# Reordered GpSimd tile loop of the FFN phase: query padding first, then coefficients, the second-RMS scale and residual one tile later, and the output-bias add last

A Trainium2 kernel in raw Bass, reviewed for correctness before it was run.

## The reference

~~~python
import numpy as np
import jax
import jax.numpy as jnp
def _softmax(x, axis=-1):
    return jax.nn.softmax(x, axis=axis)
def _gelu(x):
    return jax.nn.gelu(x, approximate=True)
def _silu(x):
    return jax.nn.silu(x)
def _sigmoid(x):
    return jax.nn.sigmoid(x)
def _layernorm(x, axis=-1, eps=1e-05):
    m = jnp.mean(x, axis=axis, keepdims=True)
    v = jnp.var(x, axis=axis, keepdims=True)
    return (x - m) / jnp.sqrt(v + eps)
def _scatter_add(tgt, idx, src, axis=0):
    return tgt.at[idx].add(src)
def _segment_sum(src, seg, n):
    return jax.ops.segment_sum(src, seg, n)
kernel_name = 'mk_early_fusion_d1_tok_img1024_r4_64d3b9'
def setup_inputs(seed: int=0):
    np.random.seed(seed)
    _w = jnp.asarray
    def _rec_inputs():
        import jax
        import jax.numpy as jnp
        _rk = jax.random.key(seed)
        x = -0.000125008 + 0.999885 * jax.random.normal(jax.random.fold_in(_rk, 1), (8, 512, 256, 4), jnp.float32)
        txt = -8.03667e-05 + 0.656214 * jax.random.normal(jax.random.fold_in(_rk, 2), (8, 77, 256), jnp.float32)
        return (x, txt)
    x, txt = _rec_inputs()
    def _L0_tok_setup():
        import jax, jax.numpy as jnp
        import numpy as np
        key = jax.random.key(seed)
        k1, k2, k3 = jax.random.split(key, 3)
        B, H, I, O, Dp1 = (4, 512, 256, 256, 4)
        x = jax.random.normal(k1, (B, H, I, Dp1), dtype=jnp.float32)
        weight = 0.1 * jax.random.normal(k2, (O, Dp1), dtype=jnp.float32)
        weighted_sum = 0.1 * jax.random.normal(k3, (O, I), dtype=jnp.float32)
        return {'x': x, 'weight': weight, 'weighted_sum': weighted_sum}
    _L0_tok_all = _L0_tok_setup()
    _L0_tok_in = {k: v for k, v in _L0_tok_all.items() if k in ('weight', 'weighted_sum')}
    del _L0_tok_all
    def _L0_attn_setup():
        import jax, jax.numpy as jnp
        import numpy as np
        import math
        DIM = 256
        NUM_HEADS = 16
        HEAD_DIM = DIM // NUM_HEADS
        LOGIT_SCALE_MAX = math.log(1.0 / 0.01)
        EPS = 1e-12
        def _l2_normalize(t):
            n = jnp.sqrt(jnp.sum(t * t, axis=-1, keepdims=True))
            return t / jnp.maximum(n, EPS)
        key = jax.random.key(seed)
        ks = jax.random.split(key, 4)
        L, N, C = (256, 8, DIM)
        scale = HEAD_DIM ** (-0.5)
        x = jax.random.normal(ks[0], (L, N, C), dtype=jnp.float32)
        in_proj_weight = jax.random.normal(ks[1], (3 * C, C), dtype=jnp.float32) * scale
        in_proj_bias = jnp.zeros((3 * C,), dtype=jnp.float32)
        logit_scale = jnp.full((NUM_HEADS, 1, 1), math.log(10.0), dtype=jnp.float32)
        head_scale = jnp.ones((NUM_HEADS, 1, 1), dtype=jnp.float32)
        out_w = jax.random.normal(ks[2], (C, C), dtype=jnp.float32) * C ** (-0.5)
        out_b = jax.random.normal(ks[3], (C,), dtype=jnp.float32) * 0.01
        return {'x': x, 'in_proj_weight': in_proj_weight, 'in_proj_bias': in_proj_bias, 'logit_scale': logit_scale, 'head_scale': head_scale, 'out_w': out_w, 'out_b': out_b}
    _L0_attn_all = _L0_attn_setup()
    _L0_attn_in = {k: v for k, v in _L0_attn_all.items() if k in ('in_proj_weight', 'in_proj_bias', 'logit_scale', 'head_scale', 'out_w', 'out_b')}
    del _L0_attn_all
    def _L0_ffn_setup():
        import jax, jax.numpy as jnp
        import numpy as np
        D = 256
        H = 16
        HD = D // H
        L = 64
        E = 8
        B, T = (4, 512)
        EPS = 1e-06
        def _glorot(k, shape):
            fan_in, fan_out = (shape[-2], shape[-1])
            lim = np.sqrt(6.0 / (fan_in + fan_out)).astype(np.float32)
            return jax.random.uniform(k, shape, jnp.float32, -lim, lim)
        def _rmsnorm(x, gamma):
            return gamma * x * jax.lax.rsqrt(jnp.mean(x * x, axis=-1, keepdims=True) + EPS)
        key = jax.random.key(seed)
        ks = jax.random.split(key, 8)
        return {'x': jax.random.normal(ks[0], (B, T, D), jnp.float32), 'gamma1': jnp.ones((D,), jnp.float32), 'Wq': _glorot(ks[1], (D, D)), 'bq': jnp.zeros((D,), jnp.float32), 'Wdown': _glorot(ks[2], (D, L)), 'bdown': jnp.zeros((L,), jnp.float32), 'Wup': _glorot(ks[3], (L, 2 * D)), 'bup': jnp.zeros((2 * D,), jnp.float32), 'Wo': _glorot(ks[4], (D, D)), 'bo': jnp.zeros((D,), jnp.float32), 'gamma2': jnp.ones((D,), jnp.float32), 'Wg': _glorot(ks[5], (D, E)), 'bg': jnp.zeros((E,), jnp.float32), 'We': _glorot(ks[6], (E, D, D))}
    _L0_ffn_all = _L0_ffn_setup()
    _L0_ffn_in = {k: v for k, v in _L0_ffn_all.items() if k in ('gamma1', 'Wq', 'bq', 'Wdown', 'bdown', 'Wup', 'bup', 'Wo', 'bo', 'gamma2', 'Wg', 'bg', 'We')}
    del _L0_ffn_all
    return {'x': x, 'txt': txt, 'L0_tok_weight': _L0_tok_in['weight'], 'L0_tok_weighted_sum': _L0_tok_in['weighted_sum'], 'L0_attn_in_proj_weight': _L0_attn_in['in_proj_weight'], 'L0_attn_in_proj_bias': _L0_attn_in['in_proj_bias'], 'L0_attn_logit_scale': _L0_attn_in['logit_scale'], 'L0_attn_head_scale': _L0_attn_in['head_scale'], 'L0_attn_out_w': _L0_attn_in['out_w'], 'L0_attn_out_b': _L0_attn_in['out_b'], 'L0_ffn_gamma1': _L0_ffn_in['gamma1'], 'L0_ffn_Wq': _L0_ffn_in['Wq'], 'L0_ffn_bq': _L0_ffn_in['bq'], 'L0_ffn_Wdown': _L0_ffn_in['Wdown'], 'L0_ffn_bdown': _L0_ffn_in['bdown'], 'L0_ffn_Wup': _L0_ffn_in['Wup'], 'L0_ffn_bup': _L0_ffn_in['bup'], 'L0_ffn_Wo': _L0_ffn_in['Wo'], 'L0_ffn_bo': _L0_ffn_in['bo'], 'L0_ffn_gamma2': _L0_ffn_in['gamma2'], 'L0_ffn_Wg': _L0_ffn_in['Wg'], 'L0_ffn_bg': _L0_ffn_in['bg'], 'L0_ffn_We': _L0_ffn_in['We']}
def reference(x, txt, L0_tok_weight, L0_tok_weighted_sum, L0_attn_in_proj_weight, L0_attn_in_proj_bias, L0_attn_logit_scale, L0_attn_head_scale, L0_attn_out_w, L0_attn_out_b, L0_ffn_gamma1, L0_ffn_Wq, L0_ffn_bq, L0_ffn_Wdown, L0_ffn_bdown, L0_ffn_Wup, L0_ffn_bup, L0_ffn_Wo, L0_ffn_bo, L0_ffn_gamma2, L0_ffn_Wg, L0_ffn_bg, L0_ffn_We):
    import jax
    import jax.numpy as jnp
    def _L0_tok_ref(x, weight, weighted_sum):
        import jax, jax.numpy as jnp
        import numpy as np
        return jnp.einsum('bhid,oi,od->bho', x, weighted_sum, weight)
    def _L0_attn_ref(x, in_proj_weight, in_proj_bias, logit_scale, head_scale, out_w, out_b):
        import jax, jax.numpy as jnp
        import numpy as np
        import math
        DIM = 256
        NUM_HEADS = 16
        HEAD_DIM = DIM // NUM_HEADS
        LOGIT_SCALE_MAX = math.log(1.0 / 0.01)
        EPS = 1e-12
        def _l2_normalize(t):
            n = jnp.sqrt(jnp.sum(t * t, axis=-1, keepdims=True))
            return t / jnp.maximum(n, EPS)
        L, N, C = x.shape
        H, hd = (NUM_HEADS, HEAD_DIM)
        qkv = x @ in_proj_weight.T + in_proj_bias
        q, k, v = jnp.split(qkv, 3, axis=-1)
        def to_heads(t):
            return t.reshape(L, N, H, hd).transpose(1, 2, 0, 3)
        q, k, v = (to_heads(q), to_heads(k), to_heads(v))
        ls = jnp.exp(jnp.minimum(logit_scale, LOGIT_SCALE_MAX))
        attn = jnp.einsum('nhld,nhmd->nhlm', _l2_normalize(q), _l2_normalize(k)) * ls
        attn = jax.nn.softmax(attn, axis=-1)
        o = jnp.einsum('nhlm,nhmd->nhld', attn, v)
        o = o * head_scale
        o = o.transpose(2, 0, 1, 3).reshape(L, N, C)
        return o @ out_w.T + out_b
    def _L0_ffn_ref(x, gamma1, Wq, bq, Wdown, bdown, Wup, bup, Wo, bo, gamma2, Wg, bg, We):
        import jax, jax.numpy as jnp
        import numpy as np
        D = 256
        H = 16
        HD = D // H
        L = 64
        E = 8
        B, T = (4, 512)
        EPS = 1e-06
        def _glorot(k, shape):
            fan_in, fan_out = (shape[-2], shape[-1])
            lim = np.sqrt(6.0 / (fan_in + fan_out)).astype(np.float32)
            return jax.random.uniform(k, shape, jnp.float32, -lim, lim)
        def _rmsnorm(x, gamma):
            return gamma * x * jax.lax.rsqrt(jnp.mean(x * x, axis=-1, keepdims=True) + EPS)
        b, t = (x.shape[0], x.shape[1])
        h = _rmsnorm(x, gamma1)
        q = (h @ Wq + bq).reshape(b, t, H, HD)
        kv = ((h @ Wdown + bdown) @ Wup + bup).reshape(b, t, H, 2 * HD)
        k, v = jnp.split(kv, 2, axis=-1)
        att = jnp.einsum('bthd,btgd->bthg', q, k) / np.sqrt(HD).astype(np.float32)
        att = jax.nn.softmax(att, axis=-1)
        out = jnp.einsum('bthg,btgd->bthd', att, v).reshape(b, t, D)
        x = x + (out @ Wo + bo)
        h2 = _rmsnorm(x, gamma2)
        gate = jax.nn.softmax(h2 @ Wg + bg, axis=-1)
        combined = jnp.einsum('btd,edf,bte->btf', h2, We, gate)
        return x + combined
    h = _L0_tok_ref(x, L0_tok_weight, L0_tok_weighted_sum)
    h = jnp.concatenate([h, txt], axis=1)
    h = h + _L0_attn_ref(_layernorm(h, axis=-1), L0_attn_in_proj_weight, L0_attn_in_proj_bias, L0_attn_logit_scale, L0_attn_head_scale, L0_attn_out_w, L0_attn_out_b)
    h = h + _L0_ffn_ref(_layernorm(h, axis=-1), L0_ffn_gamma1, L0_ffn_Wq, L0_ffn_bq, L0_ffn_Wdown, L0_ffn_bdown, L0_ffn_Wup, L0_ffn_bup, L0_ffn_Wo, L0_ffn_bo, L0_ffn_gamma2, L0_ffn_Wg, L0_ffn_bg, L0_ffn_We)
    return h
_drawn_inputs = setup_inputs
def setup_inputs(seed=0):
    import zlib
    import numpy as np
    out = dict(_drawn_inputs(seed))
    spreads = {'L0_attn_in_proj_bias': (0.0, 0.1),
     'L0_attn_logit_scale': (2.3025851249694824, 0.2),
     'L0_attn_head_scale': (1.0, 0.2),
     'L0_ffn_gamma1': (1.0, 0.6),
     'L0_ffn_bq': (0.0, 0.8),
     'L0_ffn_bdown': (0.0, 0.8),
     'L0_ffn_bup': (0.0, 0.694),
     'L0_ffn_bo': (0.0, 0.277),
     'L0_ffn_gamma2': (1.0, 0.2),
     'L0_ffn_bg': (0.0, 0.8)}
    factors = {'L0_attn_out_b': 8.0}
    for name, (base, spread) in spreads.items():
        noise = np.random.default_rng([zlib.crc32(name.encode()), seed]).standard_normal(out[name].shape)
        drawn = base * np.exp(spread * noise) if base else spread * noise
        out[name] = jnp.asarray(drawn.astype(out[name].dtype))
    for name, factor in factors.items():
        out[name] = (out[name] * factor).astype(out[name].dtype)
    return out
~~~

## The kernel before

This version passed the check below.

Parts that the change does not touch are left out, as marked.

~~~python
import concourse.bass as bass
from concourse import mybir
from contextlib import ExitStack
F32 = mybir.dt.float32
BF16 = mybir.dt.bfloat16
F16 = mybir.dt.float16
U32 = mybir.dt.uint32
I32 = mybir.dt.int32
ALU = mybir.AluOpType
ACT = mybir.ActivationFunctionType
AX = mybir.AxisListType
P = 128
B = 8
N_IMG, N_TXT = 512, 77
D = 256
KC = D // P
H, HD = 16, 16
FX = D * 4
XC = FX // P
IMG_TILES = N_IMG * B // P
TOKENS = (N_IMG + N_TXT) * B
TILES = -(-TOKENS // P)
TAIL = TOKENS - (TILES - 1) * P
LAT = 64
E = 8
BIG = float(2 ** 120)
RSQRT_MAGIC = 0x5F3759DF
LN_EPS, RMS_EPS = 1e-5, 1e-6
MEAN, RS, NM, RR = range(4)
XB = 4
AHEAD = 4
WS = 256.0
NBIAS = 3 * D + D + D + D + E
BC = -(-NBIAS // P)
def wait(eng, sem, value):
    if not isinstance(value, int) or value > 0:
        eng.wait_ge(sem, value)
def settle(eng, sem):
    eng.wait_ge(sem, 1)
def tiles_in_order(eng, body, back, ahead, unroll=2, last_ahead=None):
    first = -(-(back + 1) // unroll) * unroll
    turns = (TILES - (last_ahead or ahead) - first) // unroll
# ... lines 43 to 51 left out
def build(nc, x, txt, ws_rep, w_rep, in_w, logit, head, out_w, g1, wq, wd, bd, wu, bu, bv, bo, bq,
          wo, g2, wg, we, biases, bscale_c, ident_c, amask_c, fmask_c, out):
    with ExitStack() as ctx, ExitStack() as phase1:
        def sb(name, shape, dt=F32, stack=ctx):
            return stack.enter_context(nc.sbuf_tensor(name, shape, dt))
        def halves(name, shape):
            return sb(name + "_h", shape, F16), sb(name + "_l", shape, F16)
        def sem(name):
            return ctx.enter_context(nc.semaphore(name))
# ... lines 61 to 125 left out
        bank = [ctx.enter_context(nc.psum_tensor(f"bank{n}", [P, 512], F32)) for n in range(8)]
        def product(dst, a_h, a_l, b_h, b_l, chunks, start=True, stop=True):
            for c in range(chunks):
                nc.tensor.matmul(dst, a_h(c), b_h(c), start=start and c == 0, stop=False)
                nc.tensor.matmul(dst, a_h(c), b_l(c), start=False, stop=False)
                last = nc.tensor.matmul(dst, a_l(c), b_h(c), start=False, stop=stop and c == chunks - 1)
            return last
        def rows_times(dst, t_h, t_l, w_h, w_l, bias=None):
            last = product(dst, lambda c: t_h[:, c, :], lambda c: t_l[:, c, :], w_h, w_l, KC, stop=bias is None)
            if bias is not None:
                last = nc.tensor.matmul(dst, ones3[:, :], brow[:, bias], start=False, stop=True)
            return last
        w_in, b_in, tokw_in, c_in, txt_in, txt_zero = (sem(n) for n in ("w_in", "b_in", "tokw_in", "c_in", "txt_in", "txt_zero"))
        x_in = [sem(f"x_in{b}") for b in range(XB)]
        tokw_f, tokw_hi, tokw_ready = sem("tokw_f"), sem("tokw_hi"), sem("tokw_ready")
        ls_min, bv_ready = sem("ls_min"), sem("bv_ready")
        parts_ready, brow_in = sem("parts_ready"), sem("brow_in")
        consts_ready, link1, w_steps = sem("consts_ready"), sem("link1"), sem("w_steps")
        front_done, back_done = sem("front_done"), sem("back_done")
        hi_ready, lo_ready = sem("hi_ready"), sem("lo_ready")
# ... lines 146 to 149 left out
        lots = []
        def coefficients(pool, lo, hi, need):
            lots.append(lo)
            n = len(lots)
            pool.wait_ge(cf_ready, need)
            mean, rs, nm = (cf_all[:, lo:hi, k:k + 1].squeeze(2) for k in (MEAN, RS, NM))
            nc.gpsimd.tensor_tensor(rs, rs, ln_eps[:, :].to_broadcast([P, hi - lo]), ALU.add)
            nc.gpsimd.tensor_scalar(nm, mean, -1.0, None, ALU.mult).then_inc(veps_ready, 1)
            pool.wait_ge(veps_ready, n)
            nc.gpsimd.tensor_tensor(rs, rs, neghalf[:, lo:hi], ALU.pow).then_inc(rs_ready, 1)
            pool.wait_ge(rs_ready, n)
            nc.gpsimd.tensor_tensor(nm, nm, rs, ALU.mult).then_inc(nm_ready, 1)
            pool.wait_ge(nm_ready, n)
        with nc.Block() as block:
            @block.sync
            def _(sp):
# ... lines 166 to 171 left out
                with sp.Fori(1, IMG_TILES // XB) as g:
                    for b in range(XB):
                        sp.wait_ge(back_done, (g - 1) * XB + b + 1)
                        sp.dma_start(xbuf[b][:, :], x[bass.ds(g * (XB * P) + b * P, P), :]).then_inc(x_in[b], 16)
                sp.wait_ge(parts_ready, 3)
                for k in range(3):
# ... lines 178 to 180 left out
            def _(act):
                for c in range(XC):
                    if c % 2 == 0:
                        act.dma_start(tokw[:, c:c + 2, :], ws_rep[:, c:c + 2, :]).then_inc(tokw_in, 16)
                    if c == 0:
                        act.dma_start(tokd[:, :], w_rep).then_inc(tokw_in, 16)
                act.wait_ge(consts_ready, 1)
                nc.scalar.activation(warm[:, :], ln_eps[:, :], ACT.Copy)
                def high(i, p):
# ... lines 190 to 200 left out
                act.wait_ge(txt_zero, 1)
                act.dma_start(h_all[:, IMG_TILES:TILES - 1, :],
                              txt[0:full * P, :].rearrange("(n p) f -> p n f", p=P)).then_inc(txt_in, 16)
                act.dma_start(h_all[0:TAIL, TILES - 1, :], txt[full * P:full * P + TAIL, :]).then_inc(txt_in, 16)
                for dst, src in ((bv_s[:, :], bv), (bo_s[:, :], bo.unsqueeze(0).to_broadcast([P, D])),
                                 (bq_s[:, :], bq.unsqueeze(0).to_broadcast([P, D])), (bias_f[:, :], biases), (bias_s[:, :], bscale_c), (ls[:, :], logit.unsqueeze(0).to_broadcast([P, H]))):
                    act.dma_start(dst, src).then_inc(b_in, 16)
# ... lines 208 to 233 left out
            def _(pool):
                nc.gpsimd.memset(h_all[96:128, TILES - 1, :], 0.0).then_inc(txt_zero, 1)
                pool.wait_ge(txt_zero, 1)
                nc.gpsimd.memset(neghalf[:, :], -0.5)
                nc.gpsimd.memset(onehalf[:, :], 1.5)
                nc.gpsimd.memset(ln_eps[:, :], LN_EPS)
                nc.gpsimd.memset(rms_eps[:, :], RMS_EPS)
                nc.gpsimd.memset(one_s[:, :], 1.0)
                nc.gpsimd.memset(ones3[:, :], 1.0)
# ... lines 243 to 249 left out
                for p in range(2):
                    nc.gpsimd.memset(v48[p][:, :, 33:48], 0.0)
                    last = nc.gpsimd.memset(v48[p][:, :, 32:33], 1.0)
                last.then_inc(consts_ready, 1)
                pool.wait_ge(consts_ready, 1)
                nc.gpsimd.memset(lat[LAT:LAT + 1, :], 1.0).then_inc(consts_ready, 1)
                pool.wait_ge(consts_ready, 2)
                pool.wait_ge(b_in, 16 * 6)
                wide = bv_s[:, :].unsqueeze(2).to_broadcast([P, KC, P])
# ... lines 259 to 280 left out
                nc.gpsimd.tensor_copy(am[:, :], am_f[:, :])
                nc.gpsimd.tensor_copy(fm[:, :], fm_f[:, :]).then_inc(consts_ready, 1)
                coefficients(pool, IMG_TILES, TILES, txt_tiles + XB)
                coefficients(pool, 0, early, txt_tiles + early)
            @block.vector
            def _(dve):
# ... lines 287 to 304 left out
                def stats_kept(n, at, unscale, taken, together):
                    settle(dve, tokw_ready)
                    dve.wait_ge(taken, n)
                    nc.vector.bn_aggr(mv[:, :], st[:, :]).then_inc(together, 1)
                    dve.wait_ge(together, n)
                    nc.vector.tensor_tensor(at, mv[:, :], unscale[:, :], ALU.mult).then_inc(cf_ready, 1)
                def take(i, p):
                    dve.wait_ge(mix_done, i + 1)
                    stats(bank[4 + p][:, 0:D], st_ready)
                    nc.vector.tensor_scalar(h_all[:, bass.ds(i, 1), :].squeeze(1), bank[4 + p][:, 0:D], 1.0 / WS, None,
                                            ALU.mult).then_inc(h_ready, 1)
                    stats_kept(i + 1, cf_all[:, bass.ds(i, 1), 0:2].squeeze(1), mixed_mv, st_ready, mv_ready)
                def text(n):
                    stats(h_all[:, IMG_TILES + n, :], st_txt)
                    stats_kept(n + 1, cf_all[:, IMG_TILES + n, 0:2], plain_mv, st_txt, mv_txt)
                for b in range(XB):
                    if b >= 2:
                        low(b, b % 2)
                    if b:
                        take(b - 1, (b - 1) % 2)
                        if b == 1:
                            dve.wait_ge(txt_in, 32)
                            dve.wait_ge(consts_ready, 2)
                        for n in (range(b - 1, b) if b < XB - 1 else range(b - 1, txt_tiles)):
                            text(n)
# ... lines 330 to 401 left out
        ms2 = sb("ms2", [P, 1])
        x1 = sb("x1", [P, D])
        x1b = sb("x1b", [P, D])
        hn = sb("hn", [P, D])
        hn_h, hn_l = halves("hn_t", [P, KC, P])
        fq_t = sb("fq_t", [P, 32, H])
        kv_t = sb("kv_t", [P, H, 32])
        of = sb("of", [P, H, 32])
        x2 = sb("x2", [P, D])
        hx2 = [sb(f"hx2_{p}", [P, D]) for p in range(2)]
        junk = sb("junk", [P, D])
        ss2 = sb("ss2", [P, 1])
        t2 = sb("t2", [P, 1])
        r2 = sb("r2", [P, 1])
        h2 = sb("h2", [P, D])
        h2_t = [halves(f"h2_t{p}", [P, KC, P]) for p in range(2)]
# ... lines 418 to 433 left out
        p_mv, p_var, p_rs, p_ms, p_mse, p_rms, p_rr, p_all = (
            sem(n) for n in ("p_mv", "p_var", "p_rs", "p_ms", "p_mse", "p_rms", "p_rr", "p_all"))
        def ffn_coefficients(pool, j):
            at = bass.ds(j, 1)
            nc.gpsimd.tensor_copy(mv3[:, :], cf_all[:, at, 0:2].squeeze(1)).then_inc(p_mv, 1)
            pool.wait_ge(p_mv, j + 1)
            nc.gpsimd.tensor_tensor(vtmp[:, :], mv3[:, 1:2], ln_eps[:, :], ALU.add).then_inc(p_var, 1)
            wait(pool, p_all, j)
            pool.wait_ge(p_var, j + 1)
            nc.gpsimd.tensor_tensor(cf[:, RS:RS + 1], vtmp[:, :], neghalf[:, 0:1], ALU.pow).then_inc(p_rs, 1)
            settle(pool, consts_ready)
            pool.wait_ge(p_rs, j + 1)
            nc.gpsimd.tensor_scalar(ms[:, :], mv3[:, 1:2], cf[:, RS:RS + 1], cf[:, RS:RS + 1], ALU.mult, ALU.mult)
# ... lines 447 to 449 left out
            pool.wait_ge(p_ms, j + 1)
            nc.gpsimd.tensor_tensor(mse[:, :], ms[:, :], rms_eps[:, :], ALU.add).then_inc(p_mse, 1)
            pool.wait_ge(p_mse, j + 1)
            nc.gpsimd.tensor_tensor(ms2[:, :], mse[:, :], neghalf[:, 0:1], ALU.pow).then_inc(p_rms, 1)
            pool.wait_ge(p_rms, j + 1)
            nc.gpsimd.tensor_tensor(cf[:, RR:RR + 1], ms2[:, :], cf[:, RS:RS + 1], ALU.mult).then_inc(p_rr, 1)
            settle(pool, consts_ready)
            pool.wait_ge(p_rr, j + 1)
            nc.gpsimd.tensor_copy(cf_all[:, at, :], cf[:, :].unsqueeze(1)).then_inc(p_all, 1)
        with nc.Block() as block:
            @block.tensor
            def _(pe):
                def sums(i, p, half):
                    if not real(i, -1):
                        return
                    if half == 0:
                        settle(pe, c_in)
                        pe.wait_ge(a_prt, i)
                        pe.wait_ge(a_v, i)
# ... lines 469 to 475 left out
                def scores(pairs):
                    for pair in pairs:
                        for j in range(4):
                            q = slice(32 * j, 32 * j + 32)
                            last = nc.tensor.matmul(b_s[q, pair * 64:pair * 64 + 64], q_t[q, pair, :], k_t[q, pair, :],
                                                    start=False, stop=True, skip_group_check=True)
                    return last
                def body(i, p):
                    if real(i, 0):
                        pe.wait_ge(a_qkt, i + 1)
# ... lines 486 to 491 left out
                    if real(i, -2):
                        pe.wait_ge(a_onl, i - 1)
                        wait(pe, a_h, i - 2)
                        if isinstance(i, int) and i == 2:
                            pe.wait_ge(bvec_ready, 1)
                        rows_times(b_out[:, 0:D], on_h, on_l, lambda c: outw_h[:, c, :], lambda c: outw_l[:, c, :]).then_inc(a_out, 1)
# ... lines 498 to 521 left out
                rows_times(b_out[:, 0:D], bv_h, bv_l, lambda c: outw_h[:, c, :], lambda c: outw_l[:, c, :],
                           slice(3 * D, 4 * D)).then_inc(bvec_ps, 1)
                tiles_in_order(pe, body, 2, 3, 3)
            @block.scalar
            def _(act):
                nc.scalar.activation(ls[:, :], ls[:, :], ACT.Exp).then_inc(ls_ready, 1)
                def body(i, p):
                    if real(i, 3):
                        settle(act, tokw_ready)
                        wait(act, a_xnps, i + 3)
                        at = bass.ds(i + 3, 1)
                        nc.scalar.activation(xn[:, :], h_all[:, at, :].squeeze(1), ACT.Identity,
                                             bias=cf_all[:, at, NM:NM + 1].squeeze(1),
                                             scale=cf_all[:, at, RS:RS + 1].squeeze(1)).then_inc(a_xn, 1)
                    if real(i, 0):
                        act.wait_ge(a_sub, i + 1)
# ... lines 538 to 553 left out
                    if real(i, 2):
                        act.wait_ge(a_vm, i + 3)
                        wait(act, a_av, i)
                        nc.scalar.activation(vaug[(p + 2) % 3][:, :, 0:HD], b_v[:, 0:D], ACT.Copy, scale=1.0 / WS).then_inc(a_v, 1)
                tiles_in_order(act, body, 2, 3, 3)
            @block.vector
            def _(dve):
# ... lines 561 to 563 left out
                nc.vector.tensor_scalar(bvec[:, :], b_out[:, 0:D], 1.0 / WS, None, ALU.mult).then_inc(bvec_ready, 1)
                def body(i, p):
                    if real(i, 0):
                        dve.wait_ge(a_s, i + 1)
                        nc.vector.tensor_reduce(smax[:, :], s3, AX.X, ALU.max).then_inc(a_max, 1)
                    if real(i, -2):
                        settle(dve, tokw_ready)
                        dve.wait_ge(a_out, i - 1)
                        dve.wait_ge(p_bias, i - 1)
                        hi = h_all[:, bass.ds(i - 2, 1), :].squeeze(1)
                        nc.vector.scalar_tensor_tensor(out=hi, in0=b_out[:, 0:D], scalar=1.0 / WS, in1=hi,
                                                       op0=ALU.mult, op1=ALU.add).then_inc(a_h, 1)
                    if real(i, 0):
                        dve.wait_ge(a_max, i + 1)
# ... lines 578 to 580 left out
                    if real(i, -2):
                        settle(dve, tokw_ready)
                        dve.wait_ge(a_h, i - 1)
                        nc.vector.bn_stats(st[:, :], hi).then_inc(a_st, 1)
                        settle(dve, tokw_ready)
                        dve.wait_ge(a_st, i - 1)
                        nc.vector.bn_aggr(mv[:, :], st[:, :]).then_inc(a_mv, 1)
# ... lines 588 to 590 left out
                    if real(i, -2):
                        settle(dve, tokw_ready)
                        dve.wait_ge(a_mv, i - 1)
                        nc.vector.tensor_copy(cf_all[:, bass.ds(i - 2, 1), 0:2].squeeze(1), mv[:, :]).then_inc(a_keep, 1)
                    if real(i, 1):
                        dve.wait_ge(p_rn, i + 2)
                        if isinstance(i, int) and i == -1:
                            dve.wait_ge(ls_ready, 1)
                        nc.vector.tensor_tensor(rn[:, 0:H], rn[:, 0:H], ls[:, :], ALU.mult).then_inc(a_lsq, 1)
# ... lines 600 to 618 left out
                    if real(i, 2):
                        dve.wait_ge(a_sq, i + 3)
                        nc.vector.tensor_reduce(ss[:, :], sq[:, :, :], AX.X, ALU.add).then_inc(a_ss, 1)
                        dve.wait_ge(a_ss, i + 3)
                        nc.vector.tensor_scalar(half_ss[:, :], ss[:, :], 1e-24, 0.5, ALU.max, ALU.mult).then_inc(a_half, 1)
# ... lines 624 to 627 left out
                        nc.vector.tensor_scalar(rn[:, :].bitcast(I32), shifted[:, :].bitcast(I32), -1.0,
                                                float(RSQRT_MAGIC - (1 << 22)), ALU.mult, ALU.add).then_inc(a_guess, 1)
                    if real(i, 3):
                        dve.wait_ge(a_xth, i + 4)
                        nc.vector.tensor_tensor(xt_l[:, :, :], b_xt[:, 0:D], xt_h[:, :, :], ALU.subtract).then_inc(a_xtl, 1)
                    if real(i, -1):
                        dve.wait_ge(a_onh, i)
                        wait(dve, a_out, i - 1)
                        nc.vector.tensor_tensor(on_l[:, :, :], b_ot[:, 0:D], on_h[:, :, :], ALU.subtract).then_inc(a_onl, 1)
                tiles_in_order(dve, body, 2, 3, 3)
            @block.gpsimd
            def _(pool):
                coefficients(pool, early, IMG_TILES, TILES)
                def body(i, p):
                    if real(i, 2):
                        n = 11 * (i + 2)
                        for k in range(3):
                            for m, (o, a, b, op) in enumerate(((rt, rn, rn, ALU.mult), (rt, rt, half_ss, ALU.mult),
                                                               (rt, onehalf, rt, ALU.subtract), (rn, rn, rt, ALU.mult))):
                                if k == 0 and m == 0:
                                    pool.wait_ge(a_guess, i + 3)
                                else:
# ... lines 650 to 652 left out
                        raw = qkr[(p + 2) % 3]
                        settle(pool, consts_ready)
                        pool.wait_ge(a_qkr, i + 3)
                        pool.wait_ge(p_rn, i + 3)
# ... lines 657 to 660 left out
                    if real(i, 1):
                        if isinstance(i, int) and i == -1:
                            pool.wait_ge(bvec_ready, 1)
                        settle(pool, consts_ready)
                        pool.wait_ge(a_xn, i + 2)
                        hi = h_all[:, bass.ds(i + 1, 1), :].squeeze(1)
                        nc.gpsimd.tensor_tensor(hi, hi, bvec[:, :], ALU.add).then_inc(p_bias, 1)
                tiles_in_order(pool, body, 2, 3, 3)
                pool.wait_ge(a_keep, AHEAD)
                for j in range(AHEAD):
                    ffn_coefficients(pool, j)
        names = ("f_hn", "f_hnps", "f_hth", "f_htl", "f_q", "f_down", "f_lat", "f_lath", "f_latl", "f_qraw", "f_qpad", "f_kv", "f_kvt", "f_qt",
                 "f_s", "f_max", "f_sub", "f_exp", "f_prt", "f_av", "f_of", "f_rsum", "f_on", "f_onps", "f_onh", "f_onl",
                 "f_wo", "f_x2", "f_ss2", "f_h2", "f_h2ps", "f_h2h", "f_h2l", "f_gate", "f_gmax", "f_gexp", "f_grec",
                 "f_gmul", "f_we", "f_comb", "f_acc", "f_x1", "p_x1", "p_hx2", "p_t2", "p_r2", "out_done")
        (f_hn, f_hnps, f_hth, f_htl, f_q, f_down, f_lat, f_lath, f_latl, f_qraw, f_qpad, f_kv, f_kvt, f_qt,
         f_s, f_max, f_sub, f_exp, f_prt, f_av, f_of, f_rsum, f_on, f_onps, f_onh, f_onl,
         f_wo, f_x2, f_ss2, f_h2, f_h2ps, f_h2h, f_h2l, f_gate, f_gmax, f_gexp, f_grec,
         f_gmul, f_we, f_comb, f_acc, f_x1, p_x1, p_hx2, p_t2, p_r2, out_done) = map(sem, names)
        b_we, b_s, b_o, b_kv, b_turn, b_q, b_hn = bank[0:2], bank[2], bank[3], bank[4], bank[5], bank[6], bank[7]
        b_down, b_gate, b_wo = b_turn[0:LAT, D:D + P], b_q[:, D:D + E], b_hn[:, 0:D]
        EP = 2
        STEPS = E // EP
        with nc.Block() as block:
            @block.tensor
            def _(pe):
                def experts(i, p, s):
                    if real(i, -2):
                        wait(pe, f_comb, (i - 2) * STEPS + s - 1)
                        rows_times(b_we[s % 2][:, :], *h2_t[p], lambda c: we_h[:, c, s * EP:(s + 1) * EP, :],
                                   lambda c: we_l[:, c, s * EP:(s + 1) * EP, :]).then_inc(f_we, 1)
                def scores(pairs):
                    for pair in pairs:
                        for j in range(4):
                            q = slice(32 * j, 32 * j + 32)
                            last = nc.tensor.matmul(b_s[q, pair * 32:pair * 32 + 32],
                                                    fq_t[q, 2 * pair:2 * pair + 2, :].rearrange("r t h -> r (t h)"),
                                                    kv_t[q, :, 2 * pair:2 * pair + 2],
                                                    start=False, stop=True, skip_group_check=True)
                    return last
                def sums(pairs, p):
                    for pair in pairs:
                        for j in range(4):
                            q = slice(32 * j, 32 * j + 32)
                            last = nc.tensor.matmul(b_o[q, pair * 32:pair * 32 + 32], v48[p][q, pair, 16:48],
                                                    pr_t[0][q, pair, :], start=True, stop=True)
                    return last
                def body(i, p):
                    if real(i, 0):
                        pe.wait_ge(f_qt, i + 1)
# ... lines 711 to 745 left out
                    if real(i, 0):
                        settle(pe, c_in)
                        pe.wait_ge(f_prt, i + 1)
                        wait(pe, f_of, i)
# ... lines 750 to 753 left out
                    if real(i, -1):
                        pe.wait_ge(f_h2, i)
                        for c in range(KC):
                            last = nc.tensor.transpose(b_turn[:, c * P:(c + 1) * P], h2[:, c * P:(c + 1) * P], ident[:, :])
                        last.then_inc(f_h2ps, 1)
                    if real(i, 2):
                        pe.wait_ge(f_hn, i + 3)
                        wait(pe, f_x2, i)
                        for c in range(KC):
                            last = nc.tensor.transpose(b_hn[:, c * P:(c + 1) * P], hn[:, c * P:(c + 1) * P], ident[:, :])
                        last.then_inc(f_hnps, 1)
                    experts(i, p, 3)
                    if real(i, -1):
# ... lines 767 to 769 left out
                        rows_times(b_gate, *h2_t[1 - p], lambda c: wg_h[:, c, :], lambda c: wg_l[:, c, :],
                                   slice(6 * D, 6 * D + E)).then_inc(f_gate, 1)
                tiles_in_order(pe, body, 2, 3)
            @block.scalar
            def _(act):
                def body(i, p):
                    if real(i, -1):
                        act.wait_ge(f_onps, i)
# ... lines 778 to 795 left out
                    if real(i, -1):
                        act.wait_ge(f_x2, i)
                        wait(act, p_t2, i - 1)
                        nc.scalar.activation(junk[:, :], x2[:, :], ACT.Square, scale=D ** -0.5,
                                             accum_out=ss2[:, :]).then_inc(f_ss2, 1)
                    if real(i, 0):
                        settle(act, ls_ready)
                        wait(act, p_x1, i)
                        act.wait_ge(p_all, i + 1)
                        at = bass.ds(i, 1)
                        nc.scalar.activation(x1[:, :], h_all[:, at, :].squeeze(1), ACT.Identity,
                                             bias=cf_all[:, at, NM:NM + 1].squeeze(1),
                                             scale=cf_all[:, at, RS:RS + 1].squeeze(1)).then_inc(f_x1, 1)
                    if real(i, -1):
                        act.wait_ge(f_h2ps, i)
                        wait(act, f_gate, i - 2)
                        wait(act, f_we, (i - 2) * STEPS)
                        nc.scalar.activation(h2_t[1 - p][0][:, :, :], b_turn[:, 0:D], ACT.Copy).then_inc(f_h2h, 1)
                    if real(i, 2):
# ... lines 815 to 817 left out
                    if real(i, -1):
                        act.wait_ge(f_gmax, i)
                        wait(act, f_gmul, i - 1)
                        nc.scalar.activation(gexp[:, :], b_gate, ACT.Exp, bias=gmax[:, :],
                                             accum_out=gsum[:, :]).then_inc(f_gexp, 1)
                tiles_in_order(act, body, 2, 3)
            @block.vector
            def _(dve):
                def combine(i, p, s):
                    if not real(i, -2):
                        return
                    dve.wait_ge(f_we, (i - 2) * STEPS + s + 1)
                    if s == 0:
                        dve.wait_ge(f_gmul, i - 1)
                        dve.wait_ge(p_hx2, i - 1)
                    else:
                        dve.wait_ge(f_comb, (i - 2) * STEPS + s)
                    for k in range(EP):
                        e = s * EP + k
                        if k:
                            dve.wait_ge(f_acc, (i - 2) * STEPS + s + 1)
                        if e == E - 1:
                            wait(dve, out_done, (i - 2) * 16)
                        op = nc.vector.scalar_tensor_tensor(
                            out=(res if e == E - 1 else acc)[:, :], in0=b_we[s % 2][:, k * D:(k + 1) * D],
                            scalar=gate[p][:, e:e + 1], in1=(acc if e else hx2[p])[:, :], op0=ALU.mult, op1=ALU.add)
                        op.then_inc(f_comb if k else f_acc, 1)
                def body(i, p):
                    if real(i, -1):
                        dve.wait_ge(f_onh, i)
# ... lines 848 to 866 left out
                    if real(i, -1):
                        dve.wait_ge(f_wo, i)
                        dve.wait_ge(p_x1, i)
                        wait(dve, p_hx2, i - 1)
                        wait(dve, f_ss2, i - 1)
                        nc.vector.scalar_tensor_tensor(out=x2[:, :], in0=b_wo, scalar=1.0 / WS, in1=x1b[:, :],
                                                       op0=ALU.mult, op1=ALU.add).then_inc(f_x2, 1)
                    if real(i, 1):
                        dve.wait_ge(f_qpad, i + 2)
# ... lines 876 to 880 left out
                        nc.vector.transpose(v48[1 - p][:, :, 0:32],
                                            kv_t[:, :, :].rearrange("r g (p t) -> r p g t", t=2)).then_inc(f_qt, 1)
                    if real(i, -1):
                        dve.wait_ge(p_r2, i)
                        wait(dve, f_h2ps, i - 1)
                        nc.vector.tensor_scalar(h2[:, :], x2[:, :], r2[:, :], None, ALU.mult).then_inc(f_h2, 1)
                    combine(i, p, 2)
                    if real(i, 0):
                        dve.wait_ge(f_av, i + 1)
                        nc.vector.transpose(of[:, :, :], b_o[:, :].rearrange("r (t h) -> r h t", h=H)).then_inc(f_of, 1)
                        dve.wait_ge(f_of, i + 1)
                        nc.vector.reciprocal(rsum[:, :], of[:, :, HD:HD + 1]).then_inc(f_rsum, 1)
                    if real(i, -1):
                        dve.wait_ge(f_h2h, i)
                        nc.vector.tensor_tensor(h2_t[1 - p][1][:, :, :], b_turn[:, 0:D], h2_t[1 - p][0][:, :, :],
                                                ALU.subtract).then_inc(f_h2l, 1)
                    if real(i, 0):
                        dve.wait_ge(f_rsum, i + 1)
                        wait(dve, f_onps, i)
                        nc.vector.tensor_tensor(on[:, :, :], of[:, :, 0:HD], rsum[:, :].unsqueeze(2).to_broadcast([P, H, HD]),
                                                ALU.mult).then_inc(f_on, 1)
                    if real(i, 2):
                        dve.wait_ge(f_hth, i + 3)
                        nc.vector.tensor_tensor(hn_l[:, :, :], b_hn[:, 0:D], hn_h[:, :, :], ALU.subtract).then_inc(f_htl, 1)
                    if real(i, 3):
                        settle(dve, tokw_ready)
                        wait(dve, f_hnps, i + 3)
                        dve.wait_ge(p_all, i + 4)
                        at = bass.ds(i + 3, 1)
                        nc.vector.tensor_scalar(hn[:, :], h_all[:, at, :].squeeze(1), cf_all[:, at, MEAN:MEAN + 1].squeeze(1),
                                                cf_all[:, at, RR:RR + 1].squeeze(1), ALU.subtract, ALU.mult).then_inc(f_hn, 1)
                    if real(i, -1):
                        dve.wait_ge(f_gate, i)
                        nc.vector.tensor_reduce(gmax[:, :], b_gate, AX.X, ALU.max, negate=True).then_inc(f_gmax, 1)
                    combine(i, p, 3)
                    if real(i, -1):
                        dve.wait_ge(f_gexp, i)
                        nc.vector.reciprocal(grec[:, :], gsum[:, :]).then_inc(f_grec, 1)
                        dve.wait_ge(f_grec, i)
                        nc.vector.tensor_scalar(gate[1 - p][:, :], gexp[:, :], grec[:, :], 1.0 / WS, ALU.mult,
                                                ALU.mult).then_inc(f_gmul, 1)
                tiles_in_order(dve, body, 2, 3)
            @block.gpsimd
            def _(pool):
                def body(i, p):
                    if real(i, AHEAD) and real(i, 0):
                        ffn_coefficients(pool, i + AHEAD)
                    if real(i, 1):
                        pool.wait_ge(f_qraw, i + 2)
                        wait(pool, f_qt, i + 1)
                        nc.gpsimd.tensor_tensor(qpad[:, :, 0:HD], qraw[:, :].rearrange("p (h d) -> p h d", d=HD),
                                                bq_s[:, :].rearrange("p (h d) -> p h d", d=HD), ALU.add).then_inc(f_qpad, 1)
                    if not real(i, 0):
                        return
                    pool.wait_ge(f_x1, i + 1)
                    wait(pool, f_x2, i)
                    nc.gpsimd.tensor_tensor(x1b[:, :], x1[:, :], bo_s[:, :], ALU.add).then_inc(p_x1, 1)
                    hi = h_all[:, bass.ds(i, 1), :].squeeze(1)
                    pool.wait_ge(f_ss2, i + 1)
                    nc.gpsimd.tensor_tensor(t2[:, :], ss2[:, :], rms_eps[:, :], ALU.add).then_inc(p_t2, 1)
                    pool.wait_ge(p_t2, i + 1)
                    wait(pool, f_h2, i)
                    nc.gpsimd.tensor_tensor(r2[:, :], t2[:, :], neghalf[:, 0:1], ALU.pow).then_inc(p_r2, 1)
                    settle(pool, consts_ready)
                    wait(pool, f_acc, (i - 2) * STEPS + 1)
                    nc.gpsimd.tensor_tensor(hx2[p][:, :], hi, x2[:, :], ALU.add).then_inc(p_hx2, 1)
                tiles_in_order(pool, body, 0, 1, 2, last_ahead=4)
            @block.sync
            def _(sp):
                with sp.Fori(0, TILES - 1) as i:
                    sp.wait_ge(f_comb, (i + 1) * STEPS)
                    sp.dma_start(out[bass.ds(i * P, P), :], res[:, :]).then_inc(out_done, 16)
                sp.wait_ge(f_comb, TILES * STEPS)
                sp.dma_start(out[(TILES - 1) * P:TOKENS, :], res[0:TAIL, :]).then_inc(out_done, 16)
                sp.wait_ge(out_done, TILES * 16)
def kernel(**inputs):
    import numpy as np
    import concourse.bacc as bacc
    from concourse.bass_utils import run_bass_kernel_spmd
    a = {n: np.asarray(v) for n, v in inputs.items()}
    def rows(t):
        return np.ascontiguousarray(np.swapaxes(t, 0, 1)).reshape(t.shape[0] * t.shape[1], -1)
    def columns(v):
        return v.reshape(KC, P).T
    p, c = np.arange(P), np.arange(512)
    def mask(group, of_row, of_column):
        k = np.arange(group)[:, None]
        return np.concatenate([(of_row(p) == k), (of_column(c) != k) * -BIG], axis=1).astype(np.float32)
    arrays = {
        "x": rows(a["x"].reshape(B, N_IMG, FX)), "txt": rows(a["txt"]),
        "ws_rep": np.repeat(a["L0_tok_weighted_sum"].T, 4, axis=0).reshape(XC, P, D).transpose(1, 0, 2),
        "w_rep": np.tile(a["L0_tok_weight"].T, (P // 4, 1)),
        "in_w": a["L0_attn_in_proj_weight"].T,
        "logit": a["L0_attn_logit_scale"].reshape(H),
        "head": columns(np.repeat(a["L0_attn_head_scale"].reshape(H), HD)),
        "out_w": a["L0_attn_out_w"].T,
        "g1": columns(a["L0_ffn_gamma1"]), "wq": a["L0_ffn_Wq"],
        "wd": a["L0_ffn_Wdown"], "bd": a["L0_ffn_bdown"], "wu": a["L0_ffn_Wup"], "bu": a["L0_ffn_bup"],
        "wo": a["L0_ffn_Wo"], "g2": columns(a["L0_ffn_gamma2"]),
        "wg": a["L0_ffn_Wg"], "we": a["L0_ffn_We"],
        "ident_c": np.eye(P, dtype=np.float32),
        "amask_c": mask(4, lambda n: n % 32 // B, lambda n: n % 32 // B), "fmask_c": mask(2, lambda n: n % 32 // 16, lambda n: n % 2),
        "bv": columns(a["L0_attn_in_proj_bias"][2 * D:]), "bo": a["L0_ffn_bo"], "bq": a["L0_ffn_bq"],
        "biases": np.concatenate([a["L0_attn_in_proj_bias"], a["L0_attn_out_b"], a["L0_ffn_bq"], a["L0_ffn_bo"], a["L0_ffn_bg"],
                                  np.zeros(P * BC - NBIAS, np.float32)]).reshape(P, BC),
        "bscale_c": np.where(np.arange(P * BC) < NBIAS - E, WS, 1).astype(np.float32).reshape(P, BC),
    }
    nc = bacc.Bacc("TRN2", target_bir_lowering=False, num_devices=1)
    put, args = {}, {}
    for name, v in arrays.items():
        put[f"in_{name}"] = np.ascontiguousarray(v)
        args[name] = nc.dram_tensor(f"in_{name}", v.shape, mybir.dt.from_np(v.dtype), kind="ExternalInput").ap()
    out = nc.dram_tensor("out", (TOKENS, D), F32, kind="ExternalOutput").ap()
    build(nc, out=out, **args)
    r = run_bass_kernel_spmd(nc, [put], core_ids=[0])
    got = r.results[0]["out"].reshape(N_IMG + N_TXT, B, D)
    return np.ascontiguousarray(np.swapaxes(got, 0, 1))
~~~

## The change

The GpSimd body of the third phase is rearranged so that its padded queries come before the RMS scale, the order in which VectorE asks for them within one trip. The padded queries of tile i+1 are built first, then the coefficients of tile i+AHEAD. Then follow the RMS scale `r2` and residual `hx2` of tile i-1, and last `x1b` of tile i. The queries then no longer queue behind the ScalarE square sum of tile i-1. The loop now trails by a tile, so its `back` becomes 2 and the tile offsets and buffer parities move with it.

~~~diff
--- before.py
+++ after.py
@@ -922,30 +922,30 @@
                 tiles_in_order(dve, body, 2, 3)
             @block.gpsimd
             def _(pool):
                 def body(i, p):
-                    if real(i, AHEAD) and real(i, 0):
-                        ffn_coefficients(pool, i + AHEAD)
                     if real(i, 1):
                         pool.wait_ge(f_qraw, i + 2)
                         wait(pool, f_qt, i + 1)
                         nc.gpsimd.tensor_tensor(qpad[:, :, 0:HD], qraw[:, :].rearrange("p (h d) -> p h d", d=HD),
                                                 bq_s[:, :].rearrange("p (h d) -> p h d", d=HD), ALU.add).then_inc(f_qpad, 1)
-                    if not real(i, 0):
-                        return
-                    pool.wait_ge(f_x1, i + 1)
-                    wait(pool, f_x2, i)
-                    nc.gpsimd.tensor_tensor(x1b[:, :], x1[:, :], bo_s[:, :], ALU.add).then_inc(p_x1, 1)
-                    hi = h_all[:, bass.ds(i, 1), :].squeeze(1)
-                    pool.wait_ge(f_ss2, i + 1)
-                    nc.gpsimd.tensor_tensor(t2[:, :], ss2[:, :], rms_eps[:, :], ALU.add).then_inc(p_t2, 1)
-                    pool.wait_ge(p_t2, i + 1)
-                    wait(pool, f_h2, i)
-                    nc.gpsimd.tensor_tensor(r2[:, :], t2[:, :], neghalf[:, 0:1], ALU.pow).then_inc(p_r2, 1)
-                    settle(pool, consts_ready)
-                    wait(pool, f_acc, (i - 2) * STEPS + 1)
-                    nc.gpsimd.tensor_tensor(hx2[p][:, :], hi, x2[:, :], ALU.add).then_inc(p_hx2, 1)
-                tiles_in_order(pool, body, 0, 1, 2, last_ahead=4)
+                    if real(i, AHEAD) and real(i, 0):
+                        ffn_coefficients(pool, i + AHEAD)
+                    if real(i, -1):
+                        pool.wait_ge(f_ss2, i)
+                        nc.gpsimd.tensor_tensor(t2[:, :], ss2[:, :], rms_eps[:, :], ALU.add).then_inc(p_t2, 1)
+                        pool.wait_ge(p_t2, i)
+                        wait(pool, f_h2, i - 1)
+                        nc.gpsimd.tensor_tensor(r2[:, :], t2[:, :], neghalf[:, 0:1], ALU.pow).then_inc(p_r2, 1)
+                        settle(pool, consts_ready)
+                        wait(pool, f_acc, (i - 3) * STEPS + 1)
+                        nc.gpsimd.tensor_tensor(hx2[1 - p][:, :], h_all[:, bass.ds(i - 1, 1), :].squeeze(1), x2[:, :],
+                                                ALU.add).then_inc(p_hx2, 1)
+                    if real(i, 0):
+                        pool.wait_ge(f_x1, i + 1)
+                        wait(pool, f_x2, i)
+                        nc.gpsimd.tensor_tensor(x1b[:, :], x1[:, :], bo_s[:, :], ALU.add).then_inc(p_x1, 1)
+                tiles_in_order(pool, body, 2, 1, 2, last_ahead=AHEAD)
             @block.sync
             def _(sp):
                 with sp.Fori(0, TILES - 1) as i:
                     sp.wait_ge(f_comb, (i + 1) * STEPS)
~~~

## The check

The check is the build for the chip, then a run in the instruction-level simulator with its race detector on. The run must end, and the outputs must be finite and agree with the reference within bounds. The ways it can end:

A. it passes
B. a data race: two accesses to the same memory (SBUF, PSUM or DRAM) that nothing orders, a PSUM bank conflict among them
C. a semaphore race: a wait that different increments can meet, or an increment or clear that is not ordered with a wait and can change what the wait sees
D. deadlock or hang: instructions wait on each other for ever, whether the build finds the cycle, the simulator stops, or the run times out
E. NaN or inf turns up in an output or on the way
F. wrong values: finite, but they differ from the reference by more than the check allows
G. a read of memory that was never written or still holds another tile's data, or an access out of bounds
H. the build refuses the kernel: no space, an operand or instruction that the hardware rules do not allow, or a check of the builder such as low-precision accumulation
I. the chip stops the program with an error

## The review, before the run

**What really moved.** The old GpSimd stream was ffn(i+4), qpad(i+1), x1b(i), r2/hx2(i), and so on. The new one is qpad(i+1), ffn(i+4), r2/hx2(i-1), x1b(i). Relative to the old stream, qpad(i+1) and ffn(i+4) now precede r2/hx2(i-1), and qpad precedes ffn. x1b(i) still follows r2/hx2(i-1).

**Deadlock, the largest risk.**
- qpad(i+1) waits for `f_qraw` i+2 and `f_qt` i+1. It must not need r2, t2 or hx2 of tile i-1.
- `p_r2` i is awaited only by VectorE's h2(i-1), which already stands after `dve.wait_ge(f_qpad, i + 2)`. A qraw(i+1) that depended on it would have hung the old version too.
- On the other engines, `p_hx2` i and `p_t2` i are first awaited in body i+1 (x2(i), combine step 0, Square(i)).
- `f_qt` i+1 comes from VectorE body i-1.
- r2(i-1) needs `f_ss2` i, hence x2(i-1), hence `p_x1` i and `p_hx2` i-1. Both come from GpSimd body i-1.
- x1b(i) needs `f_x1` i+1, which ScalarE issues right after Square(i-1), and `f_x2` i, which is already signalled.
- ffn(i+4) raises `p_all` to i+5, first needed by hn(i+4) in VectorE body i+1. The visible part of `ffn_coefficients` waits only on GpSimd's own semaphores.

**Trip counts.**
- TILES is 37. With `back` 2 and unroll 2, `first` is 4 and turns = (37-4-4)//2 = 14. The loop covers 4..31 and the tail starts at 32.
- In the loop i+AHEAD reaches at most 35. ffn(36) runs at i=32.
- r2(0) runs at i=1 and r2(36) at i=37; i=38 does nothing. x1b runs for 0..36.
- `p_t2`, `p_r2`, `p_hx2` and `p_x1` each reach 37, and `p_all` reaches 37 including the four from phase two.

**Buffers.**
- `hx2[1 - p]` has the parity of tile i-1, and combine at i+1 reads the same buffer. Reuse waits for `f_acc` (i-3)*STEPS+1, the first read by tile i-3. At i=3 that is 1, at i=4 it is 5, and below that the wait is rightly skipped.
- `r2` waits for `f_h2` i-1, its last reader.
- `t2` is rewritten after `f_ss2` i. That follows VectorE body i, whose previous body waited for `p_r2` i-1, so the old read is finished.
- `x2` is read after `f_ss2` i, which implies `f_x2` i. VectorE overwrites it only after `p_hx2` and `f_ss2`.
- `x1b` waits for `f_x2` i. `x1` is guarded by `p_x1`. `qpad` keeps both of its waits.
- The Trainium skill (GPSIMD Engine Reference) says consecutive Pool instructions are no barrier between cores. The t2-to-r2 step keeps its `p_t2` wait.

**Orders formerly carried through GpSimd.**
- `f_qpad` i+2 used to imply `f_ss2` i, and no longer does. On VectorE this matters only between that wait and `p_r2` i, where `fq_t`, `kv_t` and `v48` are written.
- Their old readers are covered. scores(i) precedes the maximum earlier in body i, and `f_av` i was awaited in body i-1.
- From h2 on, VectorE holds both facts again. TensorE waits for `f_h2` i before it reaches body i+1, so its shared-bank writes stay ordered.
- GpSimd touches no PSUM.

**Semaphores.** Each of the four keeps one producer on one engine.

**Other checks.** Shapes, dtypes and operators are unchanged. `h_all[:, bass.ds(i - 1, 1), :]` is in range from i=1. The arithmetic per tile is the same.

**Least trust.** The early `qpad` deserves the least trust, because the qraw producer and five VectorE lines in that window are not shown. The argument above needs only the visible order of `f_qpad` before `p_r2`.

Chances: A 90%, B 4%, C 1%, D 3%, E 0.3%, F 1%, G 0.3%, H 0.3%, I 0.1%.

Forecast: A

## The result

The version passed the check.

## Which parts matter

Each of these was run through the same check:

- the change without its part at lines 926 to 927 (from `if real(i, AHEAD) and real(i, 0):`) of the kernel before: failed with a data race ("RaceCondition: Single-core race (core 0) / READ(cf_all) without proper synchronization with prior op WRITE(cf_all) which is Pool instruction #654, but this READ is only synchronized with Pool instructions through #653. / Prior Instruction I-6567 :  PL TensorCopy wait:S[p_rr]>=5 out=[dt.float32@cf_all_set+16:[[148, 128], [1, 4]]] in=[dt.float32@cf_set:[[4, 128], [1, 4]]]  update:S[p_all]++1")
- the change without its part at lines 933 to 947 (from `if not real(i, 0):`) of the kernel before: deadlocked ("DeadlockException: Deadlock detected! / simulate(): machine quiescent with 49 timeline(s) still parked — deadlock: /   core 0 I-3990: parked on DeviceAcquire { device: Engine { engine: PE, component: WAIT_STAGE }, role: OTHER, parts: DeviceParts { mask: 65535, mode: 0 } }")

## Why

**What decides.** The whole change passed. The two runs with a part left out show that its halves belong together, but neither tries another order of the four blocks.

**The moved coefficients call.**
- Without the part at 926 to 927, the old call stays at the top of the body and the new one follows `qpad`, so `ffn_coefficients(pool, i + AHEAD)` runs twice for one tile. The failing write has offset 16 in rows of 148 = 37·4 elements, which is tile 4. Its wait is `p_rr` 5, so j = 4 and i = 0.
- The likely reader is the second call's first copy, `mv3` from `cf_all`. No `p_all` wait stands between the first call's last write to that tile and this read. The message does not name the reader. In the passing version each call takes a new tile, so its first read meets no write of an earlier call.
- Without the part at 933 to 947, the old call is gone and the new one never comes. Phase two makes four calls, so `p_all` stays at 4. In VectorE body i = 1, tile 4's `hn` waits at `dve.wait_ge(p_all, i + 4)` for 5. In the code shown, GpSimd's `ffn_coefficients` alone raises `p_all`, and this variant makes no later call. The message names only a parked TensorE instruction, so this chain comes from the counts.

**No cycle in the new order.** In GpSimd body i, `qpad` comes first, then the coefficients, then `r2` and `hx2` of tile i-1, then `x1b` of tile i.
- VectorE waits for `f_qpad` i+2 before it waits for `p_r2` i, which is the same order.
- The block for tile i-1 needs `f_ss2` i, hence `x2` of i-1, hence `p_x1` i. That increment is in GpSimd body i-1. Had `x1b` kept its place in the body but trailed its tile by one trip, `x2` and `f_ss2` would have waited on a line standing after their own waiter (not run).

**The residual buffers.** Body i writes `hx2[1 - p]` for tile i-1, while VectorE's `combine(i, p, 0)` reads `hx2[p]` for tile i-2. Reuse waits for `f_acc` at `(i - 3) * STEPS + 1`, the first step of the tile two earlier in the same buffer. Keeping `hx2[p]` would have written the buffer that `combine` reads in the same trip (not run).

**Single buffers.**
- `x2` is read after `f_ss2` i, and VectorE overwrites it only after `wait(dve, p_hx2, i - 1)` and `wait(dve, f_ss2, i - 1)` in its next body.
- `r2` waits for `f_h2` i-1, its last reader.
- `x1b` waits for `f_x2` i.
- The step from `t2` to `r2` keeps `pool.wait_ge(p_t2, i)`.

**Trip bounds.** With `back` 2, `first` is 4 and turns is (37-4-4)//2 = 14. The first looped `f_acc` value is then 5. With `back` 1, `first` would be 2, and the register-valued wait would start at (2-3)·4+1 = -3, past the guard in `wait` that skips non-positive constants. What that does is not run. The last tile's `r2` falls at i = 37, so the loop must trail by at least one tile.

**Not settled.** No run isolates the offset by one tile, the parity, the `f_acc` value or `back`. The producer of `f_qraw` is in lines left out above; that it does not depend on the later GpSimd blocks follows from the pass and from VectorE's order, not from its own line.

## On a chip

The pass says nothing about whether the earlier `qpad` saves time on a chip. The Trainium skill (SBUF — State Buffer) states that GpSimd and VectorE share a port pair under an exclusive lock, so issue order can decide which of the two blocks; no chip run is shown.

## The review in hindsight

The forecast was right. The deciding step was the deadlock walk, above all "`p_r2` i is awaited only by VectorE's h2(i-1), which already stands after `dve.wait_ge(f_qpad, i + 2)`". It placed the wait and the increment in code order on both engines, so moving `qpad` ahead could not close a cycle through `r2`.

The section on orders formerly carried through GpSimd was also the right question for a reordering. It named the fact that `f_qpad` no longer brings along, `f_ss2` i, and bounded the stretch in which VectorE goes without it.

The line "ffn(i+4) raises `p_all` to i+5, first needed by hn(i+4) in VectorE body i+1" gives the count that runs short when the new call is missing, which fits the deadlock of that run. No real flaw stands out. The review derived from `back` 2 that the loop starts at 4, but did not say that `back` 1 would have put a negative value into the looped `f_acc` wait.

## What to carry to other kernels

When blocks are reordered within one engine's loop, list which block now comes before which, and place every wait and its increment in code order on both engines. A block shifted by one tile must take its wait counts, its buffer parity and the loop's trailing trips along. A moved call must run exactly once per tile: here running it twice gave a race on `cf_all`, and dropping it gave a deadlock.
